# A change to a kernel

A Trainium2 kernel in Tile for eight cores. Each change is traced through the code before it is run; then its result is given, and at the end why.

## The inputs

From the reference program:

~~~python
kernel_name = 'mk_seq_preln_d1_jaxref_r8_f16ede'
~~~

The reference program's inputs, by name, type and shape, before any split over the cores:

~~~text
L0_attn_x: bfloat16 [8, 256, 256]
L0_attn_Wq: bfloat16 [256, 256]
L0_attn_bq: bfloat16 [256]
L0_attn_Wk: bfloat16 [256, 256]
L0_attn_bk: bfloat16 [256]
L0_attn_Wv: bfloat16 [256, 256]
L0_attn_bv: bfloat16 [256]
L0_attn_Wo: bfloat16 [256, 256]
L0_attn_bo: bfloat16 [256]
L0_ffn_router_w: bfloat16 [256, 8]
L0_ffn_w1: bfloat16 [8, 256, 1024]
L0_ffn_w2: bfloat16 [8, 512, 256]
L0_ffn_w_gate: bfloat16 [256, 1024]
L0_ffn_w_up: bfloat16 [256, 1024]
L0_ffn_w_down: bfloat16 [1024, 256]
~~~

## The kernel

This version passes the check below.

~~~python
import concourse.bass as bass
import concourse.tile as tile
from concourse import mybir
from concourse.dve_ops import TENSOR_MUL_SAT
from concourse.kernels.custom_comms.operand import get_peer_info
from concourse.libnrt import ArmIdentity
from concourse.masks import make_identity
AF = mybir.ActivationFunctionType
ALU = mybir.AluOpType
ET = mybir.EngineType
BF = mybir.dt.bfloat16
F16 = mybir.dt.float16
F32 = mybir.dt.float32
I32 = mybir.dt.int32
U32 = mybir.dt.uint32
GROUPS = [list(range(8))]
BIG = 3.0e38
def input_shard_spec():
    return {"L0_attn_x": (("core_a", "core_b", "hbm"), None, None)}
def kernel(tc: tile.TileContext, ins: dict, outs: list) -> None:
    nc = tc.nc
    out = outs[0]
    by_logical = {a.logical: a.pa for a in (ArmIdentity(k, n=128) for k in range(128))}
    x_d = ins["L0_attn_x"]
    with tc.sbuf_pool(name="w", bufs=1) as wp, tc.sbuf_pool(name="a", bufs=1) as ap, tc.sbuf_pool(
        name="t", bufs=3
    ) as tp, tc.psum_pool(name="ps", bufs=2) as ps, tc.psum_pool(name="p1", bufs=1) as p1, tc.manual_schedule(
        engines={ET.PE, ET.Activation, ET.DVE, ET.SP}
    ):
        xt = ap.tile([128, 2, 256], BF, name="xt")
        wraw = {n: wp.tile([128, 2, 256], BF, name=f"wr_{n}") for n in "kvqo"}
        brow = {n: ap.tile([1, 256], BF, name=f"b_{n}") for n in "kvqo"}
        wr = ap.tile([128, 2, 8], BF, name="wr")
        def load_w(n):
            nc.sync.dma_start(out=wraw[n][:], in_=ins[f"L0_attn_W{n}"][:, :].rearrange("(j p) d -> p j d", p=128))
        def load_b(n):
            nc.sync.dma_start(out=brow[n][:], in_=ins[f"L0_attn_b{n}"][:].unsqueeze(0))
        def load_k(name, src, nk):
            t = wp.tile([128, nk, src.shape[-1]], BF, name=name)
            nc.sync.dma_start(out=t[:], in_=src.rearrange("(k p) e -> p k e", p=128))
            return t
        nc.sync.dma_start(out=xt[:], in_=x_d[0].rearrange("(j p) d -> p j d", p=128))
        load_w("k")
        load_w("v")
        load_b("k")
        load_b("v")
        load_w("q")
        load_b("q")
        wg = load_k("wg", ins["L0_ffn_w_gate"][:, :], 2)
        load_w("o")
        load_b("o")
        nc.sync.dma_start(out=wr[:], in_=ins["L0_ffn_router_w"][:, :].rearrange("(k p) e -> p k e", p=128))
        wu = load_k("wu", ins["L0_ffn_w_up"][:, :], 2)
        w1, w2 = [], []
        for e in range(8):
            if e == 6:
                wd = load_k("wd", ins["L0_ffn_w_down"][:, :], 8)
            w1.append(load_k(f"w1_{e}", ins["L0_ffn_w1"][e], 2))
            w2.append(load_k(f"w2_{e}", ins["L0_ffn_w2"][e], 4))
        zb = ap.tile([128, 512], BF, name="zb")
        nc.vector.memset(zb[:], 0.0)
        onesb = ap.tile([128, 256], BF, name="onesb")
        nc.vector.memset(onesb[:], 1.0)
        warm = ap.tile([1, 1], F32, name="warm")
        m1 = ap.tile([128, 1], F32, name="m1")
        nc.vector.memset(m1[:], -1.0)
        nc.scalar.activation(warm[:], m1[0:1, :], AF.Exp)
        ident = ap.tile([128, 128], BF, name="ident")
        make_identity(nc, ident[:])
        mhalf = ap.tile([128, 2], F32, name="mhalf")
        nc.gpsimd.memset(mhalf[:], -0.5)
        uinc = ap.tile([128, 256], BF, name="uinc")
        nc.gpsimd.affine_select(uinc[:], onesb[:], pattern=[[1, 256]], compare_op=ALU.is_ge, fill=0.0, base=0, channel_multiplier=-1)
        ustr = ap.tile([128, 128], BF, name="ustr")
        nc.gpsimd.affine_select(ustr[:], onesb[:, 0:128], pattern=[[1, 128]], compare_op=ALU.is_gt, fill=0.0, base=0, channel_multiplier=-1)
        def bank(name, pool=ps, shape=(128, 2, 256), dt=F32):
            return pool.tile(list(shape), dt, name=name)
        def fill(n):
            t = bank("out", p1, (128, 512))
            for _ in range(n):
                nc.tensor.matmul(t[:], lhsT=zb[:, 0:128], rhs=zb[:], start=True, stop=True)
        fill(7)
        wT = {}
        def transpose_w(n, where, pool, scale=1.0):
            p_ = bank(where, pool, dt=BF)
            for et in range(2):
                for k in range(2):
                    nc.tensor.transpose(p_[:, k, et * 128:(et + 1) * 128], wraw[n][:, et, k * 128:(k + 1) * 128], ident[:])
            wT[n] = wp.tile([128, 2, 256], BF, name=f"wT_{n}")
            nc.scalar.activation(wT[n][:], p_[:], AF.Copy, scale=scale)
        def layernorm_stats(src, mv, j, tag):
            st = tp.tile([128, 6], F32, name=f"st{tag}")
            nc.vector.bn_stats(st[:], src[:, j, :])
            nc.vector.bn_aggr(mv[:, j, :], st[:])
        def layernorm_rest(src, dst, mv, tag):
            ve = ap.tile([128, 2], F32, name=f"ve{tag}")
            nc.vector.tensor_scalar(ve[:], mv[:, :, 1], 1e-5, None, ALU.add)
            rs = ap.tile([128, 2], F32, name=f"rs{tag}")
            nc.gpsimd.tensor_tensor(rs[:], ve[:], mhalf[:], ALU.pow)
            for j in range(2):
                nc.vector.tensor_scalar(dst[:, j, :], src[:, j, :], mv[:, j, 0:1], rs[:, j:j + 1], ALU.subtract, ALU.mult)
        def transpose_act(src, name):
            d = ap.tile([128, 2, 256], BF, name=name)
            p_ = bank("misc", p1, dt=BF)
            for j in range(2):
                for k in range(2):
                    nc.tensor.transpose(p_[:, k, j * 128:(j + 1) * 128], src[:, j, k * 128:(k + 1) * 128], ident[:])
                c = slice(j * 128, (j + 1) * 128)
                nc.vector.tensor_copy(d[:, :, c], p_[:, :, c])
            return d
        xn = ap.tile([128, 2, 256], BF, name="xn")
        mv1 = ap.tile([128, 2, 2], F32, name="mv1")
        for j in range(2):
            layernorm_stats(xt, mv1, j, "1")
        layernorm_rest(xt, xn, mv1, "1")
        transpose_w("k", "g", ps)
        transpose_w("v", "u", ps)
        xnT = transpose_act(xn, "xnT")
        transpose_w("q", "g", ps)
        pk = bank("y0", p1)
        pv = bank("y1", p1)
        pq = bank("u")
        ek = ap.tile([128, 2, 256], F32, name="ek")
        eq = ap.tile([128, 2, 256], F32, name="eq")
        phk = ap.tile([128, 2, 256], F32, name="phk")
        phq = ap.tile([128, 2, 256], F32, name="phq")
        kv = ap.tile([128, 2, 256], BF, name="kv")
        for j in range(2):
            for n, dst in (("k", pk), ("v", pv)):
                for k in range(2):
                    nc.tensor.matmul(dst[:, j, :], lhsT=xnT[:, k, j * 128:(j + 1) * 128], rhs=wT[n][:, k, :], start=(k == 0), stop=False)
                if n == "k":
                    nc.tensor.matmul(dst[:, j, :], lhsT=onesb[0:1, 0:128], rhs=onesb[0:1, :], start=False, stop=False)
                nc.tensor.matmul(dst[:, j, :], lhsT=onesb[0:1, 0:128], rhs=brow[n][:], start=False, stop=True)
            nc.scalar.activation(ek[:, j, :], pk[:, j, :], AF.Exp, bias=m1[:])
            nc.vector.scalar_tensor_tensor(phk[:, j, :], ek[:, j, :], 1.0, pk[:, j, :], ALU.min, ALU.max)
            nc.vector.tensor_tensor(kv[:, j, :], phk[:, j, :], pv[:, j, :], ALU.mult)
        for et in range(2):
            c = slice(et * 128, (et + 1) * 128)
            for k in range(2):
                nc.tensor.matmul(pq[:, et, :], lhsT=wT["q"][:, k, c], rhs=xnT[:, k, :], start=(k == 0), stop=False)
            nc.tensor.matmul(pq[:, et, :], lhsT=onesb[0:1, 0:128], rhs=onesb[0:1, :], start=False, stop=False)
            nc.tensor.matmul(pq[:, et, :], lhsT=brow["q"][:, c], rhs=onesb[0:1, :], start=False, stop=True)
            nc.scalar.activation(eq[:, et, :], pq[:, et, :], AF.Exp, bias=m1[:])
            nc.vector.scalar_tensor_tensor(phq[:, et, :], eq[:, et, :], 1.0, pq[:, et, :], ALU.min, ALU.max)
        nc.scalar.activation(warm[:], m1[0:1, :], AF.Silu)
        transpose_w("o", "g", ps, 0.25)
        fill(2)
        pcs = bank("misc", p1)
        ctx = ap.tile([128, 2, 256], BF, name="ctx")
        for et in range(2):
            c = slice(et * 128, (et + 1) * 128)
            nc.tensor.matmul(pcs[:, et, :], lhsT=kv[:, 0, c], rhs=uinc[:], start=True, stop=False)
            nc.tensor.matmul(pcs[:, et, 128:256], lhsT=kv[:, 1, c], rhs=uinc[:, 0:128], start=False, stop=True)
            nc.vector.tensor_tensor(ctx[:, et, :], phq[:, et, :], pcs[:, et, :], ALU.mult)
        x1 = ap.tile([128, 2, 256], F32, name="x1")
        po = bank("g")
        po2 = bank("u")
        mv2 = ap.tile([128, 2, 2], F32, name="mv2")
        for j, p_ in enumerate((po, po2)):
            nc.tensor.matmul(p_[:, j, :], lhsT=onesb[0:1, 0:128], rhs=brow["o"][:], start=True, stop=False)
            for k in range(2):
                nc.tensor.matmul(p_[:, j, :], lhsT=ctx[:, k, j * 128:(j + 1) * 128], rhs=wT["o"][:, k, :], start=False, stop=(k == 1))
            nc.vector.tensor_tensor(x1[:, j, :], p_[:, j, :], xt[:, j, :], ALU.add)
            layernorm_stats(x1, mv2, j, "2")
        h = ap.tile([128, 2, 256], BF, name="h")
        layernorm_rest(x1, h, mv2, "2")
        fill(6)
        hT = transpose_act(h, "hT")
        iota8 = ap.tile([128, 2, 2, 8], F32, name="iota8")
        nc.gpsimd.iota(iota8[:], pattern=[[0, 4], [1, 8]], base=0, channel_multiplier=0, allow_small_or_imprecise_dtypes=True)
        iota = ap.tile([128, 512], F16, name="iota")
        nc.gpsimd.iota(iota[:], pattern=[[1, 512]], base=0, channel_multiplier=0, allow_small_or_imprecise_dtypes=True)
        iotam = ap.tile([128, 256], F16, name="iotam")
        nc.gpsimd.iota(iotam[:], pattern=[[1, 256]], base=-1024, channel_multiplier=0, allow_small_or_imprecise_dtypes=True)
        um = ap.tile([128, 128], BF, name="um")
        umt = ap.tile([128, 128], BF, name="umt")
        nc.gpsimd.tensor_scalar(umt[:], ident[:], -1024.0, None, ALU.mult)
        nc.gpsimd.tensor_tensor(um[:], umt[:], ustr[:], ALU.add)
        pl = bank("misc", p1, (128, 2, 8))
        for j in range(2):
            for k in range(2):
                nc.tensor.matmul(pl[:, j, :], lhsT=hT[:, k, j * 128:(j + 1) * 128], rhs=wr[:, k, :], start=(k == 0), stop=(k == 1))
        mx = ap.tile([128, 2, 8], F32, name="mx")
        ix = ap.tile([128, 2, 8], U32, name="ix")
        for j in range(2):
            nc.vector.max(mx[:, j, :], pl[:, j, :])
        for j in range(2):
            nc.vector.max_index(ix[:, j, :], mx[:, j, :], pl[:, j, :])
        oh = ap.tile([128, 2, 2, 8], F32, name="oh")
        gt = ap.tile([128, 2, 2, 8], F32, name="gt")
        ixb = ix[:, :, 0:2].rearrange("p j c -> p c j").unsqueeze(3).broadcast_to([128, 2, 2, 8])
        nc.vector.tensor_tensor(oh[:], iota8[:], ixb, ALU.is_equal)
        nc.vector.tensor_tensor(gt[:], iota8[:], ixb, ALU.is_gt)
        mg = ap.tile([128, 2, 2, 8], BF, name="mg")
        nc.vector.tensor_tensor(mg[:, :, 0, :], oh[:, 0], oh[:, 1], ALU.add)
        nc.vector.tensor_tensor(mg[:, :, 1, :], gt[:, 0], gt[:, 1], ALU.add)
        dl = ap.tile([128, 2], F32, name="dl")
        nc.vector.tensor_tensor(dl[:], mx[:, :, 0], mx[:, :, 1], ALU.subtract)
        th = ap.tile([128, 2], F32, name="th")
        nc.scalar.activation(th[:], dl[:], AF.Tanh, scale=0.5)
        acts = ap.tile([128, 8, 256], BF, name="acts")
        glu_pending = []
        def glu_mm(m):
            g = bank("g")
            u = bank("u")
            for dst, w in ((g, wg), (u, wu)):
                for i in range(2):
                    for k in range(2):
                        c = (m + i) * 128
                        nc.tensor.matmul(dst[:, i, :], lhsT=w[:, k, c:c + 128], rhs=hT[:, k, :], start=(k == 0), stop=(k == 1))
            sg = tp.tile([128, 2, 256], BF, name="sg")
            nc.scalar.activation(sg[:], g[:], AF.Silu)
            glu_pending.append((m, sg, u))
        def glu_mul():
            m, sg, u = glu_pending.pop(0)
            nc.vector.tensor_tensor(acts[:, m:m + 2, :], sg[:], u[:], ALU.mult)
        glu_mm(0)
        pp = bank("misc", p1, (128, 2, 2, 8))
        pc = bank("out", p1, (1, 2, 8))
        for j in range(2):
            nc.tensor.matmul(pc[:].rearrange("p a b -> p (a b)"), lhsT=onesb[:, 0:1], rhs=mg[:, j].rearrange("p a b -> p (a b)"), start=(j == 0), stop=(j == 1))
        first = True
        for c in range(2):
            for j in range(2):
                mms = [(um if c == 0 else ustr, mg[:, j, 0, :])]
                if j:
                    mms.append((onesb, mg[:, 0, 0, :]))
                if c:
                    mms += [(onesb, mg[:, 0, 1, :]), (onesb, mg[:, 1, 1, :])]
                for w, r in mms:
                    nc.tensor.matmul(pp[:, c, j, :], lhsT=w[:, 0:128], rhs=r, start=first, stop=False, skip_group_check=True)
                    first = False
        tab = ap.tile([1, 2, 8], I32, name="tab")
        nc.vector.tensor_scalar(tab[:, 0, :], pc[:, 0, :], 1.0, None, ALU.max)
        nc.vector.tensor_copy(tab[:, 1, :], pc[:, 1, :])
        pos = ap.tile([128, 2, 2, 8], F32, name="pos")
        nc.vector.tensor_copy(pos[:], pp[:])
        def load(row, eng, lo, hi):
            return nc.values_load_multi_w_load_instructions(
                tab[0:1, row, :], [eng], min_val=lo, max_val=hi,
                skip_runtime_bounds_check_because="counts and offsets of 512 sorted pairs")[1]
        P = ap.tile([128, 8, 2, 256], BF, name="P")
        def make_p(e):
            for j in range(2):
                nc.vector.tensor_scalar(P[:, e, j, :], iotam[:], pos[:, 0, j, e:e + 1], None, ALU.is_equal)
        make_p(0)
        glu_mul()
        glu_mm(2)
        make_p(1)
        make_p(2)
        glu_mul()
        glu_mm(4)
        slot = ap.tile([128, 2, 2], F32, name="slot")
        sl = ap.tile([128, 2, 2, 8], F32, name="sl")
        for c in range(2):
            nc.vector.tensor_tensor(sl[:, c], oh[:, c], pos[:, 1], ALU.mult)
        nc.vector.tensor_reduce(slot[:], sl[:], mybir.AxisListType.X, ALU.add)
        s12 = ap.tile([128, 2, 2], F32, name="s12")
        nc.vector.tensor_scalar(s12[:, 0, :], th[:], 0.5, 0.5, ALU.mult, ALU.add)
        nc.vector.tensor_scalar(s12[:, 1, :], th[:], -0.5, 0.5, ALU.mult, ALU.add)
        Pw = ap.tile([128, 2, 512], BF, name="Pw")
        for j in range(2):
            pw = tp.tile([128, 2, 512], BF, name="pw")
            for c in range(2):
                nc.gpsimd.tensor_scalar(pw[:, c, :], iota[:], slot[:, c, j:j + 1], s12[:, c, j:j + 1], ALU.is_equal, ALU.mult)
            nc.gpsimd.tensor_tensor(Pw[:, j, :], pw[:, 0, :], pw[:, 1, :], ALU.add)
        make_p(3)
        glu_mul()
        cval, sh, sa, sd = {}, [], [], []
        npe = load(0, ET.PE, 1, 256)
        nac = load(0, ET.Activation, 1, 256)
        ndv = load(0, ET.DVE, 1, 256)
        oac = load(1, ET.Activation, 0, 512)
        odv = load(1, ET.DVE, 0, 512)
        for regs, eng, n, pat in ((sh, nc.tensor, npe, lambda v: [(1, v)]), (sa, nc.scalar, nac, lambda v: [(1, v), (256, 2)]),
                                  (sd, nc.vector, ndv, lambda v: [(256, 2), (1, v)])):
            regs += [eng.shape_register(e) for e in range(8)]
            for e in range(0, 8, 4):
                eng.move_shape(regs[e:e + 4], [pat(n[i]) for i in range(e, e + 4)])
        xe, acte = [None] * 8, [None] * 8
        yb = [ap.tile([128, 768], BF, name=f"yb{k}") for k in range(2)]
        ytiles = [bank(f"y{i}", p1) for i in range(2)]
        for t in ytiles:
            nc.vector.memset(t[:], 0.0)
        def gather(e):
            px = bank("misc", p1)
            for k in range(2):
                for j in range(2):
                    nc.tensor.matmul(px[:, k, :].shape_from_register(sh[e]), lhsT=h[:, j, k * 128:(k + 1) * 128],
                                     rhs=P[:, e, j, :].shape_from_register(sh[e]), start=(j == 0), stop=(j == 1))
            xe[e] = tp.tile([128, 2, 256], BF, name="xe")
            nc.scalar.activation(xe[e][:].shape_from_register(sa[e]), px[:].shape_from_register(sa[e]), AF.Copy)
        def expert_in(e):
            act = acte[e] = tp.tile([128, 4, 256], BF, name="acte")
            for m in range(0, 4, 2):
                g = bank("g")
                u = bank("u")
                for dst, c0 in ((g, 0), (u, 512)):
                    for i in range(2):
                        for k in range(2):
                            c = c0 + (m + i) * 128
                            nc.tensor.matmul(
                                dst[:, i, :].shape_from_register(sh[e]), lhsT=w1[e][:, k, c:c + 128],
                                rhs=xe[e][:, k, :].shape_from_register(sh[e]), start=(k == 0), stop=(k == 1))
                sg = tp.tile([128, 2, 256], BF, name="sg")
                nc.scalar.activation(sg[:].shape_from_register(sa[e]), g[:].shape_from_register(sa[e]), AF.Silu)
                av, uv, sv = (t.rearrange("p i n -> p n i").shape_from_register(sd[e]) for t in (act[:, m:m + 2, :], u[:], sg[:]))
                nc.vector.custom_op(TENSOR_MUL_SAT, out=av, in0=uv, in1=sv, s0=BIG, s1=-BIG)
        def expert_out(e):
            y = ytiles[e % 2]
            for k in range(2):
                for m in range(4):
                    nc.tensor.matmul(y[:, k, :].shape_from_register(sh[e]), lhsT=w2[e][:, m, k * 128:(k + 1) * 128],
                                     rhs=acte[e][:, m, :].shape_from_register(sh[e]), start=(m == 0), stop=(m == 3))
            nc.scalar.activation(yb[0][:, bass.ds(oac[e], 256)], y[:, 0, :], AF.Copy)
            nc.vector.tensor_copy(yb[1][:, bass.ds(odv[e], 256)], y[:, 1, :])
        gather(0)
        glu_mm(6)
        make_p(4)
        glu_mul()
        gather(1)
        expert_in(0)
        ST = ap.tile([128, 4, 256], BF, name="ST")
        pf = bank("out", p1)
        for e in range(8):
            if e < 3:
                make_p(e + 5)
            if e < 6:
                gather(e + 2)
            if e < 7:
                expert_in(e + 1)
            if e == 5:
                for j in range(2):
                    for m in range(8):
                        nc.tensor.matmul(pf[:, j, :], lhsT=acts[:, m, j * 128:(j + 1) * 128], rhs=wd[:, m, :], start=(m == 0 and j == 0), stop=False, skip_group_check=True)
            expert_out(e)
            if e == 3:
                pst = bank("misc", p1, (128, 4, 256), BF)
                for s in range(4):
                    for j in range(2):
                        nc.tensor.transpose(pst[:, s, j * 128:(j + 1) * 128], Pw[:, j, s * 128:(s + 1) * 128], ident[:])
                nc.scalar.activation(ST[:], pst[:], AF.Copy)
        pys = bank("misc", p1, (128, 4, 256), BF)
        for s in range(4):
            for k in range(2):
                nc.tensor.transpose(pys[:, s, k * 128:(k + 1) * 128], yb[k][:, s * 128:(s + 1) * 128], ident[:])
        ys = ap.tile([128, 4, 256], BF, name="ys")
        nc.scalar.activation(ys[:, 0:2, :], pys[:, 0:2, :], AF.Copy)
        nc.vector.tensor_copy(ys[:, 2:4, :], pys[:, 2:4, :])
        mine = [ap.tile([128, 256], BF, name=f"mine{j}") for j in range(2)]
        every = [ap.tile([128, 8, 256], BF, name=f"every{j}") for j in range(2)]
        for j in range(2):
            nc.gpsimd.memset(every[j][:], 0.0)
        for j in range(2):
            for s in range(4):
                nc.tensor.matmul(pf[:, j, :], lhsT=ST[:, s, j * 128:(j + 1) * 128], rhs=ys[:, s, :], start=False, stop=(s == 3), skip_group_check=True)
            nc.vector.tensor_tensor(mine[j][:], pf[:, j, :], x1[:, j, :], ALU.add)
        with tc.collective(replica_groups=GROUPS, shared_outs=[t[:] for t in every], sems=2) as cc:
            for arm in tc.SwitchCoreId([ET.Pool], n=128):
                r = arm.logical % 8
                root = by_logical[arm.logical - r]
                if r == 0:
                    cc.wait_entry_barrier(synchronizes=[])
                    peers = [by_logical[arm.logical + i] for i in range(1, 8)]
                    total = sum(bin(get_peer_info(p, root).peer_dma_mask).count("1") for p in peers)
                    for j in range(2):
                        cc.wait_inc(cc.sems[j], total, acquire=[every[j][:]])
                else:
                    to = get_peer_info(arm.pa, root)
                    for j in range(2):
                        cc.remote_dma(every[j][:, r, :], mine[j][:], remote_sem=cc.sems[j], pid=to.peer_pid,
                                      routing_id=to.peer_routing_id, dma_engine_mask=to.peer_dma_mask)
        for j in range(2):
            o = out[:, j * 128:(j + 1) * 128, :].rearrange("r p d -> p r d")
            nc.sync.dma_start(out=o[:, 0, :], in_=mine[j][:])
            nc.sync.dma_start(out=o[:, 1:8, :], in_=every[j][:, 1:8, :])
~~~

## The check

Each version is built for the chip and then run in the instruction-level simulator with its race detector on. The run must end, and the outputs must be finite and agree with the reference within bounds. A version can fail by a data race, a semaphore race, a deadlock, NaN or inf, wrong values, a read of memory that it has not written, or a refusal by the build. The simulator fills memory that was never written with NaN and refuses most reads of bytes that still belong to an earlier tile. Tile gives a tile its slot at its first write; tiles of one tag take their slots in the order in which the code first writes them, while other ready work may be reordered; a deadlock over slots is found when the kernel is built.

## Change 1, to the kernel above

~~~diff
--- before.py
+++ after.py
@@ -29,12 +29,16 @@
     ):
         xt = ap.tile([128, 2, 256], BF, name="xt")
         wraw = {n: wp.tile([128, 2, 256], BF, name=f"wr_{n}") for n in "kvqo"}
-        brow = {n: ap.tile([1, 256], BF, name=f"b_{n}") for n in "kvqo"}
+        brow = {n: ap.tile([128, 256], BF, name=f"b_{n}") for n in "kvqo"}
+        for n in "kvqo":
+            nc.vector.memset(brow[n][:], 0.0)
+            if n in "kq":
+                nc.vector.memset(brow[n][32:33, :], 1.0)
         wr = ap.tile([128, 2, 8], BF, name="wr")
         def load_w(n):
             nc.sync.dma_start(out=wraw[n][:], in_=ins[f"L0_attn_W{n}"][:, :].rearrange("(j p) d -> p j d", p=128))
         def load_b(n):
-            nc.sync.dma_start(out=brow[n][:], in_=ins[f"L0_attn_b{n}"][:].unsqueeze(0))
+            nc.sync.dma_start(out=brow[n][0:1, :], in_=ins[f"L0_attn_b{n}"][:].unsqueeze(0))
         def load_k(name, src, nk):
             t = wp.tile([128, nk, src.shape[-1]], BF, name=name)
             nc.sync.dma_start(out=t[:], in_=src.rearrange("(k p) e -> p k e", p=128))
@@ -61,6 +65,10 @@
         nc.vector.memset(zb[:], 0.0)
         onesb = ap.tile([128, 256], BF, name="onesb")
         nc.vector.memset(onesb[:], 1.0)
+        sel = ap.tile([128, 256], BF, name="sel")
+        nc.vector.memset(sel[:], 0.0)
+        nc.vector.memset(sel[0:1, :], 1.0)
+        nc.vector.memset(sel[32:33, :], 1.0)
         warm = ap.tile([1, 1], F32, name="warm")
         m1 = ap.tile([128, 1], F32, name="m1")
         nc.vector.memset(m1[:], -1.0)
@@ -75,10 +83,10 @@
         nc.gpsimd.affine_select(ustr[:], onesb[:, 0:128], pattern=[[1, 128]], compare_op=ALU.is_gt, fill=0.0, base=0, channel_multiplier=-1)
         def bank(name, pool=ps, shape=(128, 2, 256), dt=F32):
             return pool.tile(list(shape), dt, name=name)
+        ytiles = [bank(f"y{i}", p1) for i in range(2)]
         def fill(n):
-            t = bank("out", p1, (128, 512))
-            for _ in range(n):
-                nc.tensor.matmul(t[:], lhsT=zb[:, 0:128], rhs=zb[:], start=True, stop=True)
+            for i in range(n):
+                nc.tensor.matmul(ytiles[i % 2][:].rearrange("p a b -> p (a b)"), lhsT=zb[:, 0:128], rhs=zb[:], start=True, stop=True)
         fill(7)
         wT = {}
         def transpose_w(n, where, pool, scale=1.0):
@@ -88,17 +96,14 @@
                     nc.tensor.transpose(p_[:, k, et * 128:(et + 1) * 128], wraw[n][:, et, k * 128:(k + 1) * 128], ident[:])
             wT[n] = wp.tile([128, 2, 256], BF, name=f"wT_{n}")
             nc.scalar.activation(wT[n][:], p_[:], AF.Copy, scale=scale)
-        def layernorm_stats(src, mv, j, tag):
+        def layernorm(src, dst, j, tag):
             st = tp.tile([128, 6], F32, name=f"st{tag}")
-            nc.vector.bn_stats(st[:], src[:, j, :])
-            nc.vector.bn_aggr(mv[:, j, :], st[:])
-        def layernorm_rest(src, dst, mv, tag):
-            ve = ap.tile([128, 2], F32, name=f"ve{tag}")
-            nc.vector.tensor_scalar(ve[:], mv[:, :, 1], 1e-5, None, ALU.add)
-            rs = ap.tile([128, 2], F32, name=f"rs{tag}")
-            nc.gpsimd.tensor_tensor(rs[:], ve[:], mhalf[:], ALU.pow)
-            for j in range(2):
-                nc.vector.tensor_scalar(dst[:, j, :], src[:, j, :], mv[:, j, 0:1], rs[:, j:j + 1], ALU.subtract, ALU.mult)
+            nc.vector.bn_stats(st[:], src)
+            mv = tp.tile([128, 2], F32, name=f"mv{tag}")
+            nc.vector.bn_aggr(mv[:], st[:])
+            rs = tp.tile([128, 1], F32, name=f"rs{tag}")
+            nc.gpsimd.tensor_scalar(rs[:], mv[:, 1:2], 1e-5, -0.5, ALU.add, ALU.pow)
+            return lambda: nc.vector.tensor_scalar(dst[:, j, :], src, mv[:, 0:1], rs[:], ALU.subtract, ALU.mult)
         def transpose_act(src, name):
             d = ap.tile([128, 2, 256], BF, name=name)
             p_ = bank("misc", p1, dt=BF)
@@ -109,17 +114,16 @@
                 nc.vector.tensor_copy(d[:, :, c], p_[:, :, c])
             return d
         xn = ap.tile([128, 2, 256], BF, name="xn")
-        mv1 = ap.tile([128, 2, 2], F32, name="mv1")
-        for j in range(2):
-            layernorm_stats(xt, mv1, j, "1")
-        layernorm_rest(xt, xn, mv1, "1")
+        norm = [layernorm(xt[:, j, :], xn, j, "1") for j in range(2)]
+        for f in norm:
+            f()
         transpose_w("k", "g", ps)
         transpose_w("v", "u", ps)
         xnT = transpose_act(xn, "xnT")
         transpose_w("q", "g", ps)
-        pk = bank("y0", p1)
-        pv = bank("y1", p1)
-        pq = bank("u")
+        pk = bank("out", p1)
+        pv = bank("u")
+        pq = bank("g")
         ek = ap.tile([128, 2, 256], F32, name="ek")
         eq = ap.tile([128, 2, 256], F32, name="eq")
         phk = ap.tile([128, 2, 256], F32, name="phk")
@@ -129,9 +133,7 @@
             for n, dst in (("k", pk), ("v", pv)):
                 for k in range(2):
                     nc.tensor.matmul(dst[:, j, :], lhsT=xnT[:, k, j * 128:(j + 1) * 128], rhs=wT[n][:, k, :], start=(k == 0), stop=False)
-                if n == "k":
-                    nc.tensor.matmul(dst[:, j, :], lhsT=onesb[0:1, 0:128], rhs=onesb[0:1, :], start=False, stop=False)
-                nc.tensor.matmul(dst[:, j, :], lhsT=onesb[0:1, 0:128], rhs=brow[n][:], start=False, stop=True)
+                nc.tensor.matmul(dst[:, j, :], lhsT=sel[:, 0:128], rhs=brow[n][:], start=False, stop=True)
             nc.scalar.activation(ek[:, j, :], pk[:, j, :], AF.Exp, bias=m1[:])
             nc.vector.scalar_tensor_tensor(phk[:, j, :], ek[:, j, :], 1.0, pk[:, j, :], ALU.min, ALU.max)
             nc.vector.tensor_tensor(kv[:, j, :], phk[:, j, :], pv[:, j, :], ALU.mult)
@@ -139,12 +141,11 @@
             c = slice(et * 128, (et + 1) * 128)
             for k in range(2):
                 nc.tensor.matmul(pq[:, et, :], lhsT=wT["q"][:, k, c], rhs=xnT[:, k, :], start=(k == 0), stop=False)
-            nc.tensor.matmul(pq[:, et, :], lhsT=onesb[0:1, 0:128], rhs=onesb[0:1, :], start=False, stop=False)
-            nc.tensor.matmul(pq[:, et, :], lhsT=brow["q"][:, c], rhs=onesb[0:1, :], start=False, stop=True)
+            nc.tensor.matmul(pq[:, et, :], lhsT=brow["q"][:, c], rhs=sel[:], start=False, stop=True)
             nc.scalar.activation(eq[:, et, :], pq[:, et, :], AF.Exp, bias=m1[:])
             nc.vector.scalar_tensor_tensor(phq[:, et, :], eq[:, et, :], 1.0, pq[:, et, :], ALU.min, ALU.max)
+        transpose_w("o", "u", ps, 0.25)
         nc.scalar.activation(warm[:], m1[0:1, :], AF.Silu)
-        transpose_w("o", "g", ps, 0.25)
         fill(2)
         pcs = bank("misc", p1)
         ctx = ap.tile([128, 2, 256], BF, name="ctx")
@@ -154,19 +155,25 @@
             nc.tensor.matmul(pcs[:, et, 128:256], lhsT=kv[:, 1, c], rhs=uinc[:, 0:128], start=False, stop=True)
             nc.vector.tensor_tensor(ctx[:, et, :], phq[:, et, :], pcs[:, et, :], ALU.mult)
         x1 = ap.tile([128, 2, 256], F32, name="x1")
-        po = bank("g")
-        po2 = bank("u")
-        mv2 = ap.tile([128, 2, 2], F32, name="mv2")
-        for j, p_ in enumerate((po, po2)):
-            nc.tensor.matmul(p_[:, j, :], lhsT=onesb[0:1, 0:128], rhs=brow["o"][:], start=True, stop=False)
-            for k in range(2):
-                nc.tensor.matmul(p_[:, j, :], lhsT=ctx[:, k, j * 128:(j + 1) * 128], rhs=wT["o"][:, k, :], start=False, stop=(k == 1))
-            nc.vector.tensor_tensor(x1[:, j, :], p_[:, j, :], xt[:, j, :], ALU.add)
-            layernorm_stats(x1, mv2, j, "2")
+        pos_ = [bank("g"), bank("u")]
+        for j, p_ in enumerate(pos_):
+            nc.tensor.matmul(p_[:, 0, :], lhsT=sel[:, 0:128], rhs=brow["o"][:], start=True, stop=False)
+            nc.tensor.matmul(p_[:, 0, :], lhsT=ident[:], rhs=xt[:, j, :], start=False, stop=False)
+        fill(2)
         h = ap.tile([128, 2, 256], BF, name="h")
-        layernorm_rest(x1, h, mv2, "2")
+        norm = []
+        for j, p_ in enumerate(pos_):
+            for k in range(2):
+                nc.tensor.matmul(p_[:, 0, :], lhsT=ctx[:, k, j * 128:(j + 1) * 128], rhs=wT["o"][:, k, :], start=False, stop=(k == 1))
+            norm.append(layernorm(p_[:, 0, :], h, j, "2"))
+            nc.scalar.activation(x1[:, j, :], p_[:, 0, :], AF.Copy)
+        for f in norm:
+            f()
         fill(6)
         hT = transpose_act(h, "hT")
+        every = [ap.tile([128, 8, 256], BF, name=f"every{j}") for j in range(2)]
+        for j in range(2):
+            nc.gpsimd.memset(every[j][:], 0.0)
         iota8 = ap.tile([128, 2, 2, 8], F32, name="iota8")
         nc.gpsimd.iota(iota8[:], pattern=[[0, 4], [1, 8]], base=0, channel_multiplier=0, allow_small_or_imprecise_dtypes=True)
         iota = ap.tile([128, 512], F16, name="iota")
@@ -242,8 +249,9 @@
                 skip_runtime_bounds_check_because="counts and offsets of 512 sorted pairs")[1]
         P = ap.tile([128, 8, 2, 256], BF, name="P")
         def make_p(e):
+            eng = nc.vector if e < 4 else nc.gpsimd
             for j in range(2):
-                nc.vector.tensor_scalar(P[:, e, j, :], iotam[:], pos[:, 0, j, e:e + 1], None, ALU.is_equal)
+                eng.tensor_scalar(P[:, e, j, :], iotam[:], pos[:, 0, j, e:e + 1], None, ALU.is_equal)
         make_p(0)
         glu_mul()
         glu_mm(2)
@@ -260,11 +268,13 @@
         nc.vector.tensor_scalar(s12[:, 0, :], th[:], 0.5, 0.5, ALU.mult, ALU.add)
         nc.vector.tensor_scalar(s12[:, 1, :], th[:], -0.5, 0.5, ALU.mult, ALU.add)
         Pw = ap.tile([128, 2, 512], BF, name="Pw")
-        for j in range(2):
-            pw = tp.tile([128, 2, 512], BF, name="pw")
+        pw = [[ap.tile([128, 512], BF, name=f"pw{j}{c}") for c in range(2)] for j in range(2)]
+        def make_pw(j):
             for c in range(2):
-                nc.gpsimd.tensor_scalar(pw[:, c, :], iota[:], slot[:, c, j:j + 1], s12[:, c, j:j + 1], ALU.is_equal, ALU.mult)
-            nc.gpsimd.tensor_tensor(Pw[:, j, :], pw[:, 0, :], pw[:, 1, :], ALU.add)
+                nc.vector.tensor_scalar(pw[j][c][:], iota[:], slot[:, c, j:j + 1], s12[:, c, j:j + 1], ALU.is_equal, ALU.mult)
+            nc.gpsimd.tensor_tensor(Pw[:, j, :], pw[j][0][:], pw[j][1][:], ALU.add)
+        for e in range(4, 8):
+            make_p(e)
         make_p(3)
         glu_mul()
         cval, sh, sa, sd = {}, [], [], []
@@ -280,9 +290,6 @@
                 eng.move_shape(regs[e:e + 4], [pat(n[i]) for i in range(e, e + 4)])
         xe, acte = [None] * 8, [None] * 8
         yb = [ap.tile([128, 768], BF, name=f"yb{k}") for k in range(2)]
-        ytiles = [bank(f"y{i}", p1) for i in range(2)]
-        for t in ytiles:
-            nc.vector.memset(t[:], 0.0)
         def gather(e):
             px = bank("misc", p1)
             for k in range(2):
@@ -317,15 +324,14 @@
             nc.vector.tensor_copy(yb[1][:, bass.ds(odv[e], 256)], y[:, 1, :])
         gather(0)
         glu_mm(6)
-        make_p(4)
         glu_mul()
         gather(1)
         expert_in(0)
         ST = ap.tile([128, 4, 256], BF, name="ST")
         pf = bank("out", p1)
         for e in range(8):
-            if e < 3:
-                make_p(e + 5)
+            if e in (1, 2):
+                make_pw(e - 1)
             if e < 6:
                 gather(e + 2)
             if e < 7:
@@ -335,7 +341,7 @@
                     for m in range(8):
                         nc.tensor.matmul(pf[:, j, :], lhsT=acts[:, m, j * 128:(j + 1) * 128], rhs=wd[:, m, :], start=(m == 0 and j == 0), stop=False, skip_group_check=True)
             expert_out(e)
-            if e == 3:
+            if e == 5:
                 pst = bank("misc", p1, (128, 4, 256), BF)
                 for s in range(4):
                     for j in range(2):
@@ -349,9 +355,6 @@
         nc.scalar.activation(ys[:, 0:2, :], pys[:, 0:2, :], AF.Copy)
         nc.vector.tensor_copy(ys[:, 2:4, :], pys[:, 2:4, :])
         mine = [ap.tile([128, 256], BF, name=f"mine{j}") for j in range(2)]
-        every = [ap.tile([128, 8, 256], BF, name=f"every{j}") for j in range(2)]
-        for j in range(2):
-            nc.gpsimd.memset(every[j][:], 0.0)
         for j in range(2):
             for s in range(4):
                 nc.tensor.matmul(pf[:, j, :], lhsT=ST[:, s, j * 128:(j + 1) * 128], rhs=ys[:, s, :], start=False, stop=(s == 3), skip_group_check=True)
~~~

### Trace

1. The hunks, in order.
 - `brow[n]` becomes [128, 256], with DVE memsets to 0 and row 32 set to 1 for k and q. The DMA fills row 0 only.
 - New `sel` [128, 256]: zero, with rows 0 and 32 one.
 - `ytiles` (tags y0, y1) is created early, and `fill` writes it instead of tag "out".
 - `layernorm` replaces the two helpers, with per-j `mv` and `rs` from `tp`. Add and pow run on GpSimd.
 - `pk` moves to "out", `pv` to "u", `pq` to "g". Bias matmuls use `sel`. The o transpose moves to "u".
 - `pos_` banks hold bias plus residual plus projection. ACT copies `x1`.
 - The memset of `every` moves up.
 - `make_p` runs on GpSimd for e >= 4. `make_pw` uses DVE, then GpSimd.
 - The memset of `ytiles` is removed. `pst` moves from e == 3 to e == 5.

2. Bias arithmetic. For k, `lhsT=sel[:, 0:128], rhs=brow[n][:]` sums partition p of `sel[p, m] * brow[p, d]`. Only p = 0 and p = 32 contribute, giving b[d] + 1. For v and o row 32 of `brow` stays 0, giving b[d]. For q the operands swap and the sum is b[c] + 1 along the output partition. The old code added ones·ones and then b, so the values agree.

3. Are all 128 rows of `brow` and `sel` written before PE reads them? `nc.vector.memset(brow[n][:], 0.0)` covers all rows, row 32 is rewritten on the same engine, and the DMA into `brow[n][0:1, :]` comes later in program order. Tile makes that DMA wait for the memset (write after write) and PE wait for both. The one-row memsets start at partitions 0 and 32, both quadrant starts. This closes.

4. PSUM space: g and u with bufs=2 take 4 banks; out, misc, y0 and y1 take 4. The total is 8, the Trainium skill's bank count per partition. `sel` adds 512 B and four `pw` tiles add 4 KiB, while the old `tp` tag `pw` (2 KiB × 3) goes away. SBUF does not grow.

5. Slot order for "g": #1 k transpose, #2 q transpose, #3 `pq`, #4 `pos_[0]`, #5 glu. For "u": #1 v transpose, #2 `pv`, #3 o transpose, #4 `pos_[1]`, #5 glu. `pq` needs #1 free, and its reader is the ACT copy to `wT["k"]`, first on ACT. The o transpose needs u#1, freed by `wT["v"]`. `pos_[0]` needs g#2, freed by `wT["q"]`. `pos_[1]` needs u#2, freed by the j=1 `kv` product on DVE, which depends only on work already issued. glu #5 needs `pq` and the o transpose, both read before. No wait points forward on PE, ACT or DVE.

6. "out": `pk`, then `pc`, then `pf`. `pk` is last read by the j=1 `phk`; `pc` is written after `glu_mm(0)` and read by `tab`; `pf` is first written at e == 5. This is linear, with no cycle.

7. Is y defined where no expert matmul writes? `expert_out` writes only n[e] columns, but ACT and DVE read 256 columns per half. The first `fill(7)` issues i = 0..6: y0 four times, y1 three times, each a full 128 × 512 write of zeros with `start=True`. So every element is written and zero. Later fills (2, 2, 6) repeat zeros and precede the experts on PE. For e = 2 the tail of y0 holds finite values of e = 0. Those land beyond offset + n and the next expert overwrites them at its offset; after e = 7 the tail lies past column 512, which `pys` does not read. The `start` flag clears bits, not data, as the Trainium skill's PSUM page states. The removed memset is replaced in full.

8. Residual group. `p_[:, 0, :]` starts with the bias matmul, then `lhsT=ident[:], rhs=xt[:, j, :]` adds xt exactly, since each output has one nonzero product. The two j's lie in different banks, so the second `start=True` does not clear the first group's bits. `fill(2)` in between touches y0 and y1 only. The ctx matmuls then add with `start=False` and stop at k == 1. The sum equals the old `x1`.

9. Do ACT and DVE meet in one PSUM bank? `bn_stats(st[:], src)` on DVE, `nc.scalar.activation(x1[:, j, :], p_[:, 0, :], ...)` on ACT, and the deferred `tensor_scalar` on DVE read one bank. The Trainium skill says overlapping reads also collide. These accesses belong to one tile, and Tile serializes any same-bank pair of two engines, so the chain is bn_stats, ACT copy, normalize. The normalize follows ACT without any ACT wait on it, so there is no cycle.

10. `layernorm` on GpSimd: `tensor_scalar(rs[:], mv[:, 1:2], 1e-5, -0.5, ALU.add, ALU.pow)` gives (var + eps)^-0.5. Operands are SBUF fp32 and no PSUM is touched. The old code already used pow on GpSimd in a `tensor_tensor`, and two-op `tensor_scalar` there with other ops; the Trainium skill does not say which ops that pairing takes, so a small refusal risk stays. The lambda captures the locals of its own call, so j and `src` are right. bufs=3 holds both live `mv` and `rs`.

11. `make_p(4..7)` on GpSimd reads `iotam` and `pos`, both SBUF; `pos` is written before. The calls stand before `gather(0)` in program order, and `gather(4)` runs at e = 2. The rows of P are disjoint from the DVE's rows 0..3. The loop's former calls for e = 4..7 are all replaced: range(4, 8) covers them.

12. `make_pw(0)` at e = 1 and `make_pw(1)` at e = 2: DVE writes four distinct `pw` tiles from `slot` and `s12` (ready before), with two fp32 pointer scalars, the same dtype as required. GpSimd adds into `Pw`. Could GpSimd hold a Pw add ahead of P rows that PE needs? Even then the add waits on DVE at e = 2, whose predecessors are `expert_in(2)` and `expert_out(1)`, needing P up to row 3, made on DVE. No cycle.

13. `pst` at e == 5 takes "misc" after `gather(7)`, the last px. PE order there is gather(7), expert_in(6), pf, expert_out(5), pst; ACT's xe[7] copy comes ahead of `ST`. `pys` follows once `ST` is copied. `Pw` was complete from e = 2, and `ST` is read only after the loop.

14. `every`: the memset precedes the collective by more than before, and `shared_outs=[t[:] for t in every]` still names the same tiles, so the entry signal still follows the memset. No other writer touches `every` in between, and the sems and totals are unchanged.

15. Weighing: no fault was found. The riskiest access is the 256-column read of y without its memset, closed by `fill(7)` writing both banks in full. Next is the shared ACT and DVE read of `pos_`, closed by Tile's bank ordering. What remains is possible refusal of the GpSimd add-pow pairing. The forecast is a pass.

Verdict before the run: it passes the check (chance of passing: 86 in 100).

### Result

The version was refused by the build.

~~~text
AssertionError: tensor_scalar on nc.gpsimd: op0=add and op1=pow must each be one of bypass, add, subtract, mult, max, min, is_equal, is_gt, is_ge, is_le, is_lt, the Pool engine's TENSOR_SCALAR op set (neuron-cc: NCC_IXCG966 "Instruction engine check failed (Pool)"; a bit-vector op pair is a Vector-engine-only form there, NCC_IBIR766). not_equal and the bit-vector ops run on nc.vector.tensor_scalar; divide, pow, mod and abs_max on neither engine's tensor_scalar
~~~

## Trying a fix

The message rejects `tensor_scalar` on `nc.gpsimd` with op0=add and op1=pow: both ops must be in the Pool set, and pow is not. The only such line is in `layernorm`, `nc.gpsimd.tensor_scalar(rs[:], mv[:, 1:2], 1e-5, -0.5, ALU.add, ALU.pow)`, which the change wrote. Step 10 saw the pairing as a small risk only. The message also bars pow from the Vector engine's `tensor_scalar`, so moving the line there is no cure. A repair has to give (var + 1e-5)^-0.5 through another form. The passing kernel built pow as a GpSimd `tensor_tensor` against `mhalf`, which is still filled with -0.5. Splitting the line into a one-op add and that `tensor_tensor` keeps both ops on GpSimd and each j separate. The other GpSimd `tensor_scalar` lines use only mult or is_equal, both listed.

~~~diff
--- before.py
+++ after.py
@@ -103,5 +103,7 @@
             nc.vector.bn_aggr(mv[:], st[:])
             rs = tp.tile([128, 1], F32, name=f"rs{tag}")
-            nc.gpsimd.tensor_scalar(rs[:], mv[:, 1:2], 1e-5, -0.5, ALU.add, ALU.pow)
+            ve = tp.tile([128, 1], F32, name=f"ve{tag}")
+            nc.gpsimd.tensor_scalar(ve[:], mv[:, 1:2], 1e-5, None, ALU.add)
+            nc.gpsimd.tensor_tensor(rs[:], ve[:], mhalf[:, 0:1], ALU.pow)
             return lambda: nc.vector.tensor_scalar(dst[:, j, :], src, mv[:, 0:1], rs[:], ALU.subtract, ALU.mult)
         def transpose_act(src, name):
~~~

Add alone is in the printed set, and the pow form was accepted before on fp32 SBUF operands; all three operands are now [128, 1]. `ve` brings two small tags with 3 slots each, for two tiles per tag, so no slot wait arises. Both Pool steps cover the same partitions and Tile orders them by data. What remains is a fault that the refusal hid, such as in the new PSUM order or the moved y tiles; the trace of those holds. Chance of passing: 86 in 100.

The patched version passed the check.

The run confirms that the refused pow was the only obstacle: the build takes add alone and the `tensor_tensor` pow, and the outputs agree; the patched version was not run on a chip. The patch cures the fault. It gives up only the fused form, at the price of one more GpSimd instruction and a small `ve` tile per call. The rest of the change stays, and the printed lines show no other place to mend.

## Why change 1 failed

Whether an op is legal depends on the instruction form and on the engine, and for `tensor_scalar` on `nc.gpsimd` the build checks each op of a pair on its own. The set comes from the message. Before the change the code kept inside it by splitting the work: the addition ran in `nc.vector.tensor_scalar(ve[:], mv[:, :, 1], 1e-5, None, ALU.add)`, and only the power went to GpSimd.

On a chip. The build refuses this version, so no program exists and nothing reaches a chip.

The trace in hindsight. Step 10 went wrong. It quoted the refused instruction and noted that the passing code had pow only in a `tensor_tensor` and only other ops in a two-op GpSimd `tensor_scalar`. It then called the pairing "a small refusal risk" and left it there. What was assumed is that an op accepted in one instruction form is accepted in another.

The printed code gave a warning, though not the list: the replaced `layernorm_rest` spent a whole tile, `mhalf`, on feeding -0.5 to a `tensor_tensor` pow. No `tensor_scalar` in the passing kernel carries pow. The op list itself comes from the message.

Two asides are false without harm to the argument. Step 5 calls the copy to `wT["k"]` first on ACT, but the `AF.Exp` warm-up stands before it. Step 11 speaks of the loop's former calls for e = 4..7, but `make_p(4)` stood before the loop, which made only 5..7.

To carry over. When a change fuses two steps into one GpSimd `tensor_scalar`, check each op against that instruction's own op set; pow being accepted in a GpSimd `tensor_tensor` does not carry over.
